# A change to a kernel

A Trainium2 kernel in Tile for eight cores. Each change is traced through the code before it is run; then its result is given, and at the end why.

## The inputs

From the reference program:

~~~python
kernel_name = 'mk_xattn_ffn_d1_seqx_r4_6b7252'
~~~

The reference program's inputs, by name, type and shape, before any split over the cores:

~~~text
x: bfloat16 [2, 512, 1024]
ctx_4096: bfloat16 [2, 1024, 1024]
L0_xattn_x1_scale: bfloat16 [1]
L0_xattn_x1_zp: bfloat16 [1]
L0_xattn_x2_scale: bfloat16 [1]
L0_xattn_x2_zp: bfloat16 [1]
L0_ffn_gate_w: bfloat16 [8, 1024]
L0_ffn_base_w: bfloat16 [1024, 1024]
L0_ffn_base_b: bfloat16 [1024]
L0_ffn_lora_A: bfloat16 [8, 16, 1024]
L0_ffn_lora_B: bfloat16 [8, 1024, 16]
~~~

## The kernel

This version passes the check below.

~~~python
from concourse import bass, mybir
from concourse.libnrt import PhysicalAddress, get_dma_mask_from_physical, logical_to_physical_core_id
from concourse.masks import make_identity
F32 = mybir.dt.float32
BF16 = mybir.dt.bfloat16
F16 = mybir.dt.float16
ALU = mybir.AluOpType
AF = mybir.ActivationFunctionType
ET = mybir.EngineType
P = 128
D = 1024
E = 8
R = 16
EPS = 1e-5
OFF = 1024.0
HALF = 512
def input_shard_spec():
    return {
        "x": ("core_a", ("core_b", "hbm"), None),
        "ctx_4096": ("core_a", None, None),
    }
def _phys(logical, arm):
    return logical_to_physical_core_id(logical % 128, arm.node_id_4, trn_type="TRN2")
def kernel(tc, ins, outs):
    nc = tc.nc
    out = outs[0][:, :, :].flatten_outer_dims()
    x = ins["x"][:, :, :].flatten_outer_dims()
    ctx = ins["ctx_4096"][:, :, :].flatten_outer_dims()
    W = ins["L0_ffn_base_w"][:, :]
    Bv = ins["L0_ffn_base_b"]
    A = ins["L0_ffn_lora_A"][:, :, :].flatten_outer_dims()
    LB, G = ins["L0_ffn_lora_B"][:, :, :], ins["L0_ffn_gate_w"][:, :]
    sc = [ins[f"L0_xattn_{n}"] for n in ("x1_scale", "x1_zp", "x2_scale", "x2_zp")]
    v, s, g, pe, sy = nc.vector, nc.scalar, nc.gpsimd, nc.tensor, nc.sync
    with (
        tc.sbuf_pool(name="const", bufs=1) as cp,
        tc.sbuf_pool(name="work", bufs=1) as wp,
        tc.psum_pool(name="pst", bufs=3) as pst,
        tc.psum_pool(name="psm", bufs=1) as psm,
    ):
        def col(nm, n=1, dt=F32):
            return cp.tile([P, n], dt, name=nm)
        ev = [wp.tile([P, 8, 512], BF16, name=f"ev{h}") for h in range(2)]
        res = [wp.tile([P, 8, 512], BF16, name=f"res{h}") for h in range(2)]
        mine = [wp.tile([P, 512], BF16, name=f"mine{h}") for h in range(2)]
        with (
            tc.manual_schedule(),
            tc.collective(
                replica_groups=[list(range(8))],
                shared_outs=[ev[0][:], ev[1][:], res[0][:], res[1][:]],
                sems=6,
            ) as cc,
        ):
            scal = col("scal", 4, BF16)
            xt = wp.tile([P, D], BF16, name="xt")
            cv = ctx.rearrange("(h p j) n -> p h j n", h=2, j=4)
            ct = [wp.tile([P, 2, D], BF16, name=f"ct{c}") for c in range(4)]
            wsh = wp.tile([P, D], BF16, name="wsh")
            at = wp.tile([P, D], BF16, name="at")
            gt = wp.tile([E, D], BF16, name="gt")
            bvt = wp.tile([1, D], BF16, name="bvt")
            lbt = wp.tile([64, E, 256], BF16, name="lbt")
            for h in range(2):
                sy.dma_start(xt[:, h * HALF : (h + 1) * HALF], x[:, h * HALF : (h + 1) * HALF])
            for i in (2, 3, 0, 1):
                s.dma_start(scal[:, i : i + 1], sc[i][:].rearrange("(a b) -> a b", b=1).broadcast_to([P, 1]))
            for j in range(2):
                sy.dma_start(ct[0][:, j], cv[:, 0, j, :])
            sy.dma_start(ct[1][:], cv[:, 0, 2:4, :])
            pid = nc.sync.partition_id()
            Wv = W.rearrange("(h r q) d -> h r q d", h=2, q=64)
            for h in range(2):
                sy.dma_start(
                    wsh[h * 64 : (h + 1) * 64, :],
                    Wv[h, bass.ds(pid, 1)].rearrange("r q d -> (r q) d"),
                )
            sy.dma_start(ct[2][:], cv[:, 1, 0:2, :])
            sy.dma_start(at[:], A)
            sy.dma_start(gt[:], G)
            sy.dma_start(ct[3][:], cv[:, 1, 2:4, :])
            sy.dma_start(lbt[:], LB.rearrange("e (p j) r -> p e (j r)", j=16))
            sy.dma_start(bvt[:], Bv[:].rearrange("(a b) -> a b", a=1))
            zt = cp.tile([P, HALF], BF16, name="zt")
            v.memset(zt[:], 0.0)
            nhalf = col("nhalf")
            v.memset(nhalf[:], -0.5)
            onesc = col("onesc", 1, F16)
            v.memset(onesc[:], 1.0)
            onesr = cp.tile([1, P], BF16, name="onesr")
            v.memset(onesr[:], 1.0)
            warm = col("warm")
            s.activation(warm[:], nhalf[:], AF.Sigmoid)
            idh = cp.tile([P, P], F16, name="idh")
            make_identity(nc, idh[:])
            idb = cp.tile([P, P], BF16, name="idb")
            v.tensor_copy(idb[:], idh[:])
            o = [psm.tile([P, HALF], F32, name=f"o{h}") for h in range(2)]
            def keep_warm(n):
                for _ in range(n):
                    pe.matmul(o[1][:], zt[:, 0:P], zt[:], start=True, stop=True)
            keep_warm(11)
            st1 = cp.tile([P, 2, 6], F32, name="st1")
            for h in range(2):
                v.bn_stats(st1[:, h, :], xt[:, h * HALF : (h + 1) * HALF])
            mv1 = col("mv1", 2)
            v.bn_aggr(mv1[:], st1[:])
            ve1 = col("ve1")
            g.tensor_scalar(ve1[:], mv1[:, 1:2], 1.0, EPS, op0=ALU.mult, op1=ALU.add)
            rstd1 = col("rstd1")
            g.tensor_tensor(rstd1[:], ve1[:], nhalf[:], op=ALU.pow)
            sf = col("sf", 4)
            v.tensor_copy(sf[:], scal[:])
            rs = col("rs", 4)
            v.reciprocal(rs[:], sf[:])
            zo = col("zo", 4)
            v.tensor_scalar(zo[:], sf[:], OFF, None, op0=ALU.add)
            rs1, z1o, rs2, z2o = rs[:, 0:1], zo[:, 1:2], rs[:, 2:3], zo[:, 3:4]
            q2 = [wp.tile([P, 2, D], F16, name=f"q2_{c}") for c in range(4)]
            def p1(eng, b):
                o_, i_ = q2[b // 2][:, b % 2], ct[b // 2][:, b % 2]
                if eng is s:
                    s.activation(o_, i_, AF.Identity, scale=rs2, bias=z2o)
                else:
                    eng.tensor_scalar(o_, i_, rs2, z2o, op0=ALU.mult, op1=ALU.add)
            y = [psm.tile([P, HALF], F32, name=f"y{h}") for h in range(2)]
            q1 = wp.tile([P, D], F16, name="q1")
            q1T = wp.tile([P, 2, 4, P], F16, name="q1T")
            def p2(b):
                o_ = q2[b // 2][:, b % 2]
                v.tensor_scalar(o_, o_, OFF, OFF + 255.0, op0=ALU.max, op1=ALU.min)
            def mm1(b):
                for h in range(2):
                    pe.matmul(
                        y[h][:],
                        q1T[:, b // 4, b % 4, :],
                        q2[b // 2][:, b % 2, h * HALF : (h + 1) * HALF],
                        start=False,
                        stop=b == 7,
                    )
            p1(s, 0)
            a1 = col("a1")
            v.tensor_mul(a1[:], rstd1[:], rs1)
            nb1 = col("nb1")
            v.tensor_scalar(nb1[:], mv1[:, 0:1], a1[:], z1o, op0=ALU.mult, op1=ALU.subtract)
            nz1 = col("nz1")
            g.tensor_scalar(nz1[:], z1o, -1.0, 0.0, op0=ALU.mult, op1=ALU.add)
            p1(g, 1)
            cs = col("cs")
            g.tensor_mul(cs[:], sf[:, 0:1], sf[:, 2:3])
            rcs = col("rcs")
            g.tensor_mul(rcs[:], rs1, rs2)
            hib = col("hib", 1, BF16)
            g.tensor_copy(hib[:], rcs[:])
            hif = col("hif")
            g.tensor_copy(hif[:], hib[:])
            lof = col("lof")
            g.tensor_sub(lof[:], rcs[:], hif[:])
            Lhi = cp.tile([P, P], BF16, name="Lhi")
            g.tensor_scalar(Lhi[:], idb[:], hif[:], 0.0, op0=ALU.mult, op1=ALU.add)
            Llo = cp.tile([P, P], BF16, name="Llo")
            g.tensor_scalar(Llo[:], idb[:], lof[:], 0.0, op0=ALU.mult, op1=ALU.add)
            ncz = col("ncz")
            g.tensor_mul(ncz[:], cs[:], z2o)
            p1(g, 4)
            Rhi = cp.tile([1, P], BF16, name="Rhi")
            g.tensor_scalar(Rhi[:], onesr[:], hif[0:1], 0.0, op0=ALU.mult, op1=ALU.add)
            Rlo = cp.tile([1, P], BF16, name="Rlo")
            g.tensor_scalar(Rlo[:], onesr[:], lof[0:1], 0.0, op0=ALU.mult, op1=ALU.add)
            ecs = col("ecs")
            g.tensor_mul(ecs[:], rcs[:], rcs[:])
            g.tensor_scalar(ecs[:], ecs[:], EPS, 0.0, op0=ALU.mult, op1=ALU.add)
            tpq = []
            for h in range(2):
                sl = slice(h * HALF, (h + 1) * HALF)
                v.tensor_scalar(q1[:, sl], xt[:, sl], a1[:], nb1[:], op0=ALU.mult, op1=ALU.subtract)
                v.tensor_scalar(q1[:, sl], q1[:, sl], OFF, OFF + 255.0, op0=ALU.max, op1=ALU.min)
                tp = pst.tile([P, 4, P], F16, name="tp")
                for j in range(4):
                    pe.transpose(tp[:, j, :], q1[:, bass.ds(h * HALF + j, P, step=4)], idh[:])
                tpq.append(tp)
            p2(0)
            v.tensor_scalar(q1T[:, 0], tpq[0][:], z1o, None, op0=ALU.subtract)
            s.activation(q1T[:, 1], tpq[1][:], AF.Identity, bias=nz1[:])
            for h in range(2):
                sl = slice(h * HALF, (h + 1) * HALF)
                pe.matmul(y[h][:], Lhi[:], xt[:, sl], start=True, stop=False)
                pe.matmul(y[h][:], Llo[:], xt[:, sl], start=False, stop=False)
            p2(1)
            mm1(0)
            mm1(1)
            tpw = pst.tile([P, 8, P], BF16, name="tp")
            for k in range(8):
                pe.transpose(tpw[:, k, :], wsh[:, k * P : (k + 1) * P], idb[:])
            sh = wp.tile([P, 2, 8, 64], BF16, name="sh")
            p1(v, 2)
            p2(2)
            p1(s, 3)
            for h in range(2):
                s.copy(sh[:, h], tpw[:, :, h * 64 : (h + 1) * 64])
            rsum = psm.tile([P, 1], F32, name="sm")
            for k in range(8):
                pe.matmul(rsum[:], q1T[:, k // 4, k % 4, :], onesc[:], start=k == 0, stop=k == 7)
            mm1(2)
            p2(3)
            mm1(3)
            for h in range(2):
                inc = cc.remote_dma_broadcast_einops(
                    ev[h][:],
                    sh[:, h].rearrange("p k q -> p (k q)"),
                    remote_sem=cc.sems[h],
                    repeat="R p f -> S p R f",
                )
                cc.wait_inc(cc.sems[h], inc, acquire=[ev[h][:]])
            tpa = pst.tile([P, 8, P], BF16, name="tp")
            for k in range(8):
                pe.transpose(tpa[:, k, :], at[:, k * P : (k + 1) * P], idb[:])
            tpg = pst.tile([P, 8, E], BF16, name="tp")
            for k in range(8):
                pe.transpose(tpg[:, k, :], gt[:, k * P : (k + 1) * P], idb[0:E, 0:E])
            AT = wp.tile([P, 8, P + E], BF16, name="AT")
            s.copy(AT[:, :, 0:P], tpa[:])
            s.copy(AT[:, :, P:], tpg[:])
            p1(g, 6)
            p1(v, 5)
            p2(4)
            mm1(4)
            p2(5)
            mm1(5)
            p1(v, 7)
            p2(7)
            p2(6)
            mm1(6)
            mm1(7)
            lb2 = wp.tile([64, 16, E, R], BF16, name="lb2")
            g.tensor_copy(
                lb2[:].rearrange("p j e r -> p e j r"),
                lbt[:].rearrange("p e (j r) -> p e j r", r=R),
            )
            junk = wp.tile([P, HALF], BF16, name="junk")
            ss = col("ss", 2)
            v.tensor_scalar(junk[:], y[0][:], 1.0, None, op0=ALU.mult, op1=ALU.add, accum_out=ss[:, 0:1])
            junk2 = wp.tile([P, HALF], BF16, name="junk2")
            s.activation(junk2[:], y[1][:], AF.Identity, accum_out=ss[:, 1:2])
            nmean = col("nmean")
            v.tensor_scalar(nmean[:], ss[:, 0:1], ss[:, 1:2], -1.0 / D, op0=ALU.add, op1=ALU.mult)
            xn = wp.tile([P, D], BF16, name="xn")
            v.tensor_scalar(xn[:, 0:HALF], y[0][:], nmean[:], None, op0=ALU.add)
            s.activation(xn[:, HALF:], y[1][:], AF.Identity, bias=nmean[:])
            xnT = wp.tile([P, 8, P], BF16, name="xnT")
            keep_warm(5)
            for h in range(2):
                tp = pst.tile([P, 4, P], BF16, name="tp")
                for k in range(4):
                    pe.transpose(tp[:, k, :], xn[:, (h * 4 + k) * P : (h * 4 + k + 1) * P], idb[:])
                v.tensor_copy(xnT[:, h * 4 : h * 4 + 4], tp[:])
                keep_warm(2 - h)
            vv = col("vv", 2)
            for h in range(2):
                s.activation(junk2[:], y[h][:], AF.Square, bias=nmean[:], accum_out=vv[:, h : h + 1])
            vs = col("vs")
            g.tensor_add(vs[:], vv[:, 0:1], vv[:, 1:2])
            g.tensor_scalar(vs[:], vs[:], 1.0 / D, ecs[:], op0=ALU.mult, op1=ALU.add)
            rstd = col("rstd")
            g.tensor_tensor(rstd[:], vs[:], nhalf[:], op=ALU.pow)
            rstd2 = col("rstd2")
            g.tensor_scalar(rstd2[:], rstd[:], 2.0, 0.0, op0=ALU.mult, op1=ALU.add)
            corr = col("corr")
            v.tensor_mul(corr[:], rsum[:], ncz[:])
            ncorr = col("ncorr")
            g.tensor_scalar(ncorr[:], corr[:], -1.0, 0.0, op0=ALU.mult, op1=ALU.add)
            lg = psm.tile([P, P + E], F32, name="sm")
            for k in range(8):
                pe.matmul(lg[:], xnT[:, k, :], AT[:, k, :], start=k == 0, stop=k == 7)
            def mm2(h):
                evv = ev[h][:].rearrange("p r (k q) -> p k r q", q=64)
                for k in range(8):
                    pe.matmul(o[h][:], xnT[:, k, :], evv[:, k], start=k == 0, stop=False)
            top = col("top", 8)
            v.max(top[:], lg[:, P:])
            tsum = col("tsum")
            v.tensor_scalar(tsum[:], top[:, 0:1], top[:, 1:2], -1.0, op0=ALU.add, op1=ALU.mult)
            nb = col("nb")
            v.tensor_mul(nb[:], tsum[:], rstd[:])
            sg = col("sg", E)
            s.activation(sg[:], lg[:, P:], AF.Sigmoid, scale=rstd2[:], bias=nb[:])
            BT = wp.tile([P, D], BF16, name="BT")
            tpb = pst.tile([P, 16, 64], BF16, name="tp")
            for j in range(16):
                pe.transpose(tpb[:, j, :], lb2[:, j].rearrange("p e r -> p (e r)"), idb[0:64, 0:64])
            s.copy(BT[:].rearrange("q (p j) -> q j p", j=16), tpb[:])
            for h in range(2):
                sl = slice(h * HALF, (h + 1) * HALF)
                pe.matmul(y[h][:], Rhi[:], bvt[:, sl], start=False, stop=False, skip_group_check=True)
                pe.matmul(y[h][:], Rlo[:], bvt[:, sl], start=False, stop=True, skip_group_check=True)
            x2b = wp.tile([P, D], F32, name="x2b")
            for h in range(2):
                sl = slice(h * HALF, (h + 1) * HALF)
                s.activation(x2b[:, sl], y[h][:], AF.Identity, scale=cs[:], bias=ncorr[:])
            mm2(0)
            wm = col("wm", E)
            v.scalar_tensor_tensor(wm[:], lg[:, P:], top[:, 1:2], sg[:], op0=ALU.is_ge, op1=ALU.mult)
            wl = cp.tile([P, E, R], BF16, name="wl")
            v.scalar_tensor_tensor(
                wl[:],
                lg[:, 0:P].rearrange("p (e r) -> p e r", r=R),
                2.0,
                wm[:].unsqueeze(2).broadcast_to([P, E, R]),
                op0=ALU.mult,
                op1=ALU.mult,
            )
            tpl = pst.tile([P, P], BF16, name="tp")
            pe.transpose(tpl[:], wl[:].rearrange("p e r -> p (e r)"), idb[:])
            wlT = cp.tile([P, P], BF16, name="wlT")
            v.tensor_copy(wlT[:], tpl[:])
            pe.matmul(o[0][:], wlT[:], BT[:, 0:HALF], start=False, stop=True)
            v.scalar_tensor_tensor(mine[0][:], o[0][:], rstd[:], x2b[:, 0:HALF], op0=ALU.mult, op1=ALU.add)
            mm2(1)
            pe.matmul(o[1][:], wlT[:], BT[:, HALF:], start=False, stop=True)
            v.scalar_tensor_tensor(mine[1][:], o[1][:], rstd[:], x2b[:, HALF:], op0=ALU.mult, op1=ALU.add)
            outv = out.rearrange("(r p) f -> p r f", p=P)
            for arm in tc.SwitchCoreId([ET.Pool, ET.SP]):
                me = arm.logical % 8
                base = arm.logical - me
                if me:
                    dst = _phys(base, arm)
                    mask = get_dma_mask_from_physical(arm.pa.phys, dst)
                    pa = PhysicalAddress.from_phys(dst)
                    for h in range(2):
                        cc.remote_dma(
                            res[h][:, me, :],
                            mine[h][:],
                            remote_sem=cc.sems[2 + 2 * h + (me >= 4)],
                            pid=pa.pnc,
                            routing_id=pa.rid,
                            dma_engine_mask=mask,
                        )
                else:
                    incs = [0, 0]
                    for r in range(1, 8):
                        m = get_dma_mask_from_physical(_phys(base + r, arm), arm.pa.phys)
                        incs[r >= 4] += m.bit_count()
                    for h in range(2):
                        sy.dma_start(outv[:, 0, h * HALF : (h + 1) * HALF], mine[h][:])
                        cc.wait_inc(cc.sems[2 + 2 * h], incs[0], acquire=[res[h][:, 1:4]])
                        sy.dma_start(outv[:, 1:4, h * HALF : (h + 1) * HALF], res[h][:, 1:4])
                    for h in range(2):
                        cc.wait_inc(cc.sems[3 + 2 * h], incs[1], acquire=[res[h][:, 4:8]])
                        sy.dma_start(outv[:, 4:8, h * HALF : (h + 1) * HALF], res[h][:, 4:8])
~~~

## The check

Each version is built for the chip and then run in the instruction-level simulator with its race detector on. The run must end, and the outputs must be finite and agree with the reference within bounds. A version can fail by a data race, a semaphore race, a deadlock, NaN or inf, wrong values, a read of memory that it has not written, or a refusal by the build. The simulator fills memory that was never written with NaN and refuses most reads of bytes that still belong to an earlier tile. Tile gives a tile its slot at its first write; tiles of one tag take their slots in the order in which the code first writes them, while other ready work may be reordered; a deadlock over slots is found when the kernel is built.

## Change 1, to the kernel above

~~~diff
--- before.py
+++ after.py
@@ -14,6 +14,7 @@
 EPS = 1e-5
 OFF = 1024.0
 HALF = 512
+WA = 64 + R + 1
 def input_shard_spec():
     return {
         "x": ("core_a", ("core_b", "hbm"), None),
@@ -28,7 +29,7 @@
     ctx = ins["ctx_4096"][:, :, :].flatten_outer_dims()
     W = ins["L0_ffn_base_w"][:, :]
     Bv = ins["L0_ffn_base_b"]
-    A = ins["L0_ffn_lora_A"][:, :, :].flatten_outer_dims()
+    A = ins["L0_ffn_lora_A"][:, :, :]
     LB, G = ins["L0_ffn_lora_B"][:, :, :], ins["L0_ffn_gate_w"][:, :]
     sc = [ins[f"L0_xattn_{n}"] for n in ("x1_scale", "x1_zp", "x2_scale", "x2_zp")]
     v, s, g, pe, sy = nc.vector, nc.scalar, nc.gpsimd, nc.tensor, nc.sync
@@ -40,7 +41,7 @@
     ):
         def col(nm, n=1, dt=F32):
             return cp.tile([P, n], dt, name=nm)
-        ev = [wp.tile([P, 8, 512], BF16, name=f"ev{h}") for h in range(2)]
+        ev = [wp.tile([P, 8, 8, n], BF16, name=f"ev{h}") for h, n in enumerate((WA, 64))]
         res = [wp.tile([P, 8, 512], BF16, name=f"res{h}") for h in range(2)]
         mine = [wp.tile([P, 512], BF16, name=f"mine{h}") for h in range(2)]
         with (
@@ -55,29 +56,28 @@
             xt = wp.tile([P, D], BF16, name="xt")
             cv = ctx.rearrange("(h p j) n -> p h j n", h=2, j=4)
             ct = [wp.tile([P, 2, D], BF16, name=f"ct{c}") for c in range(4)]
-            wsh = wp.tile([P, D], BF16, name="wsh")
-            at = wp.tile([P, D], BF16, name="at")
-            gt = wp.tile([E, D], BF16, name="gt")
+            ws = [wp.tile([n, D], BF16, name=f"ws{h}") for h, n in enumerate((WA, 64))]
             bvt = wp.tile([1, D], BF16, name="bvt")
             lbt = wp.tile([64, E, 256], BF16, name="lbt")
+            def load_scal(eng, i):
+                eng.dma_start(scal[:, i : i + 1], sc[i][:].rearrange("(a b) -> a b", b=1).broadcast_to([P, 1]))
             for h in range(2):
                 sy.dma_start(xt[:, h * HALF : (h + 1) * HALF], x[:, h * HALF : (h + 1) * HALF])
-            for i in (2, 3, 0, 1):
-                s.dma_start(scal[:, i : i + 1], sc[i][:].rearrange("(a b) -> a b", b=1).broadcast_to([P, 1]))
+            for i in (2, 3):
+                load_scal(s, i)
+            for i in (0, 1):
+                load_scal(g, i)
             for j in range(2):
                 sy.dma_start(ct[0][:, j], cv[:, 0, j, :])
             sy.dma_start(ct[1][:], cv[:, 0, 2:4, :])
             pid = nc.sync.partition_id()
             Wv = W.rearrange("(h r q) d -> h r q d", h=2, q=64)
             for h in range(2):
-                sy.dma_start(
-                    wsh[h * 64 : (h + 1) * 64, :],
-                    Wv[h, bass.ds(pid, 1)].rearrange("r q d -> (r q) d"),
-                )
-            sy.dma_start(ct[2][:], cv[:, 1, 0:2, :])
-            sy.dma_start(at[:], A)
-            sy.dma_start(gt[:], G)
-            sy.dma_start(ct[3][:], cv[:, 1, 2:4, :])
+                sy.dma_start(ws[h][0:64, :], Wv[h, bass.ds(pid, 1)].rearrange("r q d -> (r q) d"))
+            sy.dma_start(ws[0][64 : 64 + R, :], A[bass.ds(pid, 1)].rearrange("e r d -> (e r) d"))
+            sy.dma_start(ws[0][64 + R :, :], G[bass.ds(pid, 1), :])
+            for c in (2, 3):
+                sy.dma_start(ct[c][:], cv[:, 1, (c - 2) * 2 : (c - 2) * 2 + 2, :])
             sy.dma_start(lbt[:], LB.rearrange("e (p j) r -> p e (j r)", j=16))
             sy.dma_start(bvt[:], Bv[:].rearrange("(a b) -> a b", a=1))
             zt = cp.tile([P, HALF], BF16, name="zt")
@@ -93,7 +93,6 @@
             idh = cp.tile([P, P], F16, name="idh")
             make_identity(nc, idh[:])
             idb = cp.tile([P, P], BF16, name="idb")
-            v.tensor_copy(idb[:], idh[:])
             o = [psm.tile([P, HALF], F32, name=f"o{h}") for h in range(2)]
             def keep_warm(n):
                 for _ in range(n):
@@ -104,10 +103,9 @@
                 v.bn_stats(st1[:, h, :], xt[:, h * HALF : (h + 1) * HALF])
             mv1 = col("mv1", 2)
             v.bn_aggr(mv1[:], st1[:])
-            ve1 = col("ve1")
-            g.tensor_scalar(ve1[:], mv1[:, 1:2], 1.0, EPS, op0=ALU.mult, op1=ALU.add)
             rstd1 = col("rstd1")
-            g.tensor_tensor(rstd1[:], ve1[:], nhalf[:], op=ALU.pow)
+            g.scalar_tensor_tensor(rstd1[:], mv1[:, 1:2], EPS, nhalf[:], op0=ALU.add, op1=ALU.pow)
+            v.tensor_copy(idb[:], idh[:])
             sf = col("sf", 4)
             v.tensor_copy(sf[:], scal[:])
             rs = col("rs", 4)
@@ -116,8 +114,8 @@
             v.tensor_scalar(zo[:], sf[:], OFF, None, op0=ALU.add)
             rs1, z1o, rs2, z2o = rs[:, 0:1], zo[:, 1:2], rs[:, 2:3], zo[:, 3:4]
             q2 = [wp.tile([P, 2, D], F16, name=f"q2_{c}") for c in range(4)]
-            def p1(eng, b):
-                o_, i_ = q2[b // 2][:, b % 2], ct[b // 2][:, b % 2]
+            def p1(eng, b, lo=0, hi=D):
+                o_, i_ = q2[b // 2][:, b % 2, lo:hi], ct[b // 2][:, b % 2, lo:hi]
                 if eng is s:
                     s.activation(o_, i_, AF.Identity, scale=rs2, bias=z2o)
                 else:
@@ -125,11 +123,11 @@
             y = [psm.tile([P, HALF], F32, name=f"y{h}") for h in range(2)]
             q1 = wp.tile([P, D], F16, name="q1")
             q1T = wp.tile([P, 2, 4, P], F16, name="q1T")
-            def p2(b):
-                o_ = q2[b // 2][:, b % 2]
+            def p2(b, lo=0, hi=D):
+                o_ = q2[b // 2][:, b % 2, lo:hi]
                 v.tensor_scalar(o_, o_, OFF, OFF + 255.0, op0=ALU.max, op1=ALU.min)
-            def mm1(b):
-                for h in range(2):
+            def mm1(b, hs=(0, 1)):
+                for h in hs:
                     pe.matmul(
                         y[h][:],
                         q1T[:, b // 4, b % 4, :],
@@ -142,11 +140,9 @@
             v.tensor_mul(a1[:], rstd1[:], rs1)
             nb1 = col("nb1")
             v.tensor_scalar(nb1[:], mv1[:, 0:1], a1[:], z1o, op0=ALU.mult, op1=ALU.subtract)
+            p1(g, 1)
             nz1 = col("nz1")
             g.tensor_scalar(nz1[:], z1o, -1.0, 0.0, op0=ALU.mult, op1=ALU.add)
-            p1(g, 1)
-            cs = col("cs")
-            g.tensor_mul(cs[:], sf[:, 0:1], sf[:, 2:3])
             rcs = col("rcs")
             g.tensor_mul(rcs[:], rs1, rs2)
             hib = col("hib", 1, BF16)
@@ -159,16 +155,11 @@
             g.tensor_scalar(Lhi[:], idb[:], hif[:], 0.0, op0=ALU.mult, op1=ALU.add)
             Llo = cp.tile([P, P], BF16, name="Llo")
             g.tensor_scalar(Llo[:], idb[:], lof[:], 0.0, op0=ALU.mult, op1=ALU.add)
+            p1(g, 4)
+            cs = col("cs")
+            g.tensor_mul(cs[:], sf[:, 0:1], sf[:, 2:3])
             ncz = col("ncz")
-            g.tensor_mul(ncz[:], cs[:], z2o)
-            p1(g, 4)
-            Rhi = cp.tile([1, P], BF16, name="Rhi")
-            g.tensor_scalar(Rhi[:], onesr[:], hif[0:1], 0.0, op0=ALU.mult, op1=ALU.add)
-            Rlo = cp.tile([1, P], BF16, name="Rlo")
-            g.tensor_scalar(Rlo[:], onesr[:], lof[0:1], 0.0, op0=ALU.mult, op1=ALU.add)
-            ecs = col("ecs")
-            g.tensor_mul(ecs[:], rcs[:], rcs[:])
-            g.tensor_scalar(ecs[:], ecs[:], EPS, 0.0, op0=ALU.mult, op1=ALU.add)
+            g.tensor_scalar(ncz[:], z2o, cs[:], -1.0, op0=ALU.mult, op1=ALU.mult)
             tpq = []
             for h in range(2):
                 sl = slice(h * HALF, (h + 1) * HALF)
@@ -181,6 +172,22 @@
             p2(0)
             v.tensor_scalar(q1T[:, 0], tpq[0][:], z1o, None, op0=ALU.subtract)
             s.activation(q1T[:, 1], tpq[1][:], AF.Identity, bias=nz1[:])
+            sh = [wp.tile([P, 8, n], BF16, name=f"sh{h}") for h, n in enumerate((WA, 64))]
+            for h, n in enumerate((WA, 64)):
+                tpw = pst.tile([P, 8, n], BF16, name="tp")
+                for k in range(8):
+                    pe.transpose(tpw[:, k, :], ws[h][:, k * P : (k + 1) * P], idb[0:n, 0:n])
+                s.copy(sh[h][:], tpw[:])
+                if h == 0:
+                    p1(s, 3)
+            for h in range(2):
+                inc = cc.remote_dma_broadcast_einops(
+                    ev[h][:].rearrange("p r k q -> p r (k q)"),
+                    sh[h][:].rearrange("p k q -> p (k q)"),
+                    remote_sem=cc.sems[h],
+                    repeat="R p f -> S p R f",
+                )
+                cc.wait_inc(cc.sems[h], inc, acquire=[ev[h][:]])
             for h in range(2):
                 sl = slice(h * HALF, (h + 1) * HALF)
                 pe.matmul(y[h][:], Lhi[:], xt[:, sl], start=True, stop=False)
@@ -188,42 +195,21 @@
             p2(1)
             mm1(0)
             mm1(1)
-            tpw = pst.tile([P, 8, P], BF16, name="tp")
-            for k in range(8):
-                pe.transpose(tpw[:, k, :], wsh[:, k * P : (k + 1) * P], idb[:])
-            sh = wp.tile([P, 2, 8, 64], BF16, name="sh")
-            p1(v, 2)
-            p2(2)
-            p1(s, 3)
-            for h in range(2):
-                s.copy(sh[:, h], tpw[:, :, h * 64 : (h + 1) * 64])
             rsum = psm.tile([P, 1], F32, name="sm")
             for k in range(8):
                 pe.matmul(rsum[:], q1T[:, k // 4, k % 4, :], onesc[:], start=k == 0, stop=k == 7)
+            p1(v, 2)
+            p2(2)
             mm1(2)
             p2(3)
             mm1(3)
-            for h in range(2):
-                inc = cc.remote_dma_broadcast_einops(
-                    ev[h][:],
-                    sh[:, h].rearrange("p k q -> p (k q)"),
-                    remote_sem=cc.sems[h],
-                    repeat="R p f -> S p R f",
-                )
-                cc.wait_inc(cc.sems[h], inc, acquire=[ev[h][:]])
-            tpa = pst.tile([P, 8, P], BF16, name="tp")
-            for k in range(8):
-                pe.transpose(tpa[:, k, :], at[:, k * P : (k + 1) * P], idb[:])
-            tpg = pst.tile([P, 8, E], BF16, name="tp")
-            for k in range(8):
-                pe.transpose(tpg[:, k, :], gt[:, k * P : (k + 1) * P], idb[0:E, 0:E])
-            AT = wp.tile([P, 8, P + E], BF16, name="AT")
-            s.copy(AT[:, :, 0:P], tpa[:])
-            s.copy(AT[:, :, P:], tpg[:])
-            p1(g, 6)
-            p1(v, 5)
+            corr = col("corr")
+            v.tensor_mul(corr[:], rsum[:], ncz[:])
+            p1(s, 5)
             p2(4)
             mm1(4)
+            p1(s, 6, 0, HALF)
+            p1(g, 6, HALF, D)
             p2(5)
             mm1(5)
             p1(v, 7)
@@ -231,78 +217,75 @@
             p2(6)
             mm1(6)
             mm1(7)
+            ecs = col("ecs")
+            g.tensor_mul(ecs[:], rcs[:], rcs[:])
+            g.tensor_scalar(ecs[:], ecs[:], EPS * D, 0.0, op0=ALU.mult, op1=ALU.add)
             lb2 = wp.tile([64, 16, E, R], BF16, name="lb2")
             g.tensor_copy(
                 lb2[:].rearrange("p j e r -> p e j r"),
                 lbt[:].rearrange("p e (j r) -> p e j r", r=R),
             )
-            junk = wp.tile([P, HALF], BF16, name="junk")
+            Rhi = cp.tile([1, P], BF16, name="Rhi")
+            g.tensor_scalar(Rhi[:], onesr[:], hif[0:1], 0.0, op0=ALU.mult, op1=ALU.add)
+            Rlo = cp.tile([1, P], BF16, name="Rlo")
+            g.tensor_scalar(Rlo[:], onesr[:], lof[0:1], 0.0, op0=ALU.mult, op1=ALU.add)
+            junk = wp.tile([P, D], BF16, name="junk")
             ss = col("ss", 2)
-            v.tensor_scalar(junk[:], y[0][:], 1.0, None, op0=ALU.mult, op1=ALU.add, accum_out=ss[:, 0:1])
-            junk2 = wp.tile([P, HALF], BF16, name="junk2")
-            s.activation(junk2[:], y[1][:], AF.Identity, accum_out=ss[:, 1:2])
+            v.tensor_scalar(junk[:, 0:HALF], y[0][:], 1.0, None, op0=ALU.mult, op1=ALU.add, accum_out=ss[:, 0:1])
+            s.activation(junk[:, HALF:], y[1][:], AF.Identity, accum_out=ss[:, 1:2])
             nmean = col("nmean")
             v.tensor_scalar(nmean[:], ss[:, 0:1], ss[:, 1:2], -1.0 / D, op0=ALU.add, op1=ALU.mult)
             xn = wp.tile([P, D], BF16, name="xn")
             v.tensor_scalar(xn[:, 0:HALF], y[0][:], nmean[:], None, op0=ALU.add)
             s.activation(xn[:, HALF:], y[1][:], AF.Identity, bias=nmean[:])
             xnT = wp.tile([P, 8, P], BF16, name="xnT")
-            keep_warm(5)
+            keep_warm(3)
+            BT = wp.tile([P, D], BF16, name="BT")
+            tpb = pst.tile([P, 16, 64], BF16, name="tp")
+            for j in range(16):
+                pe.transpose(tpb[:, j, :], lb2[:, j].rearrange("p e r -> p (e r)"), idb[0:64, 0:64])
             for h in range(2):
                 tp = pst.tile([P, 4, P], BF16, name="tp")
                 for k in range(4):
                     pe.transpose(tp[:, k, :], xn[:, (h * 4 + k) * P : (h * 4 + k + 1) * P], idb[:])
                 v.tensor_copy(xnT[:, h * 4 : h * 4 + 4], tp[:])
-                keep_warm(2 - h)
-            vv = col("vv", 2)
-            for h in range(2):
-                s.activation(junk2[:], y[h][:], AF.Square, bias=nmean[:], accum_out=vv[:, h : h + 1])
-            vs = col("vs")
-            g.tensor_add(vs[:], vv[:, 0:1], vv[:, 1:2])
-            g.tensor_scalar(vs[:], vs[:], 1.0 / D, ecs[:], op0=ALU.mult, op1=ALU.add)
+            vv = col("vv")
+            s.activation(junk[:], xn[:], AF.Square, accum_out=vv[:])
+            rr = col("rr")
+            g.scalar_tensor_tensor(rr[:], vv[:], ecs[:], nhalf[:], op0=ALU.add, op1=ALU.pow)
+            rstd2 = col("rstd2")
+            g.tensor_scalar(rstd2[:], rr[:], 64.0, 0.0, op0=ALU.mult, op1=ALU.add)
             rstd = col("rstd")
-            g.tensor_tensor(rstd[:], vs[:], nhalf[:], op=ALU.pow)
-            rstd2 = col("rstd2")
-            g.tensor_scalar(rstd2[:], rstd[:], 2.0, 0.0, op0=ALU.mult, op1=ALU.add)
-            corr = col("corr")
-            v.tensor_mul(corr[:], rsum[:], ncz[:])
-            ncorr = col("ncorr")
-            g.tensor_scalar(ncorr[:], corr[:], -1.0, 0.0, op0=ALU.mult, op1=ALU.add)
-            lg = psm.tile([P, P + E], F32, name="sm")
-            for k in range(8):
-                pe.matmul(lg[:], xnT[:, k, :], AT[:, k, :], start=k == 0, stop=k == 7)
-            def mm2(h):
-                evv = ev[h][:].rearrange("p r (k q) -> p k r q", q=64)
-                for k in range(8):
-                    pe.matmul(o[h][:], xnT[:, k, :], evv[:, k], start=k == 0, stop=False)
-            top = col("top", 8)
-            v.max(top[:], lg[:, P:])
-            tsum = col("tsum")
-            v.tensor_scalar(tsum[:], top[:, 0:1], top[:, 1:2], -1.0, op0=ALU.add, op1=ALU.mult)
-            nb = col("nb")
-            v.tensor_mul(nb[:], tsum[:], rstd[:])
-            sg = col("sg", E)
-            s.activation(sg[:], lg[:, P:], AF.Sigmoid, scale=rstd2[:], bias=nb[:])
-            BT = wp.tile([P, D], BF16, name="BT")
-            tpb = pst.tile([P, 16, 64], BF16, name="tp")
-            for j in range(16):
-                pe.transpose(tpb[:, j, :], lb2[:, j].rearrange("p e r -> p (e r)"), idb[0:64, 0:64])
-            s.copy(BT[:].rearrange("q (p j) -> q j p", j=16), tpb[:])
+            g.tensor_scalar(rstd[:], rr[:], 32.0, 0.0, op0=ALU.mult, op1=ALU.add)
             for h in range(2):
                 sl = slice(h * HALF, (h + 1) * HALF)
                 pe.matmul(y[h][:], Rhi[:], bvt[:, sl], start=False, stop=False, skip_group_check=True)
                 pe.matmul(y[h][:], Rlo[:], bvt[:, sl], start=False, stop=True, skip_group_check=True)
+            v.tensor_copy(BT[:].rearrange("q (p j) -> q j p", j=16), tpb[:])
             x2b = wp.tile([P, D], F32, name="x2b")
-            for h in range(2):
-                sl = slice(h * HALF, (h + 1) * HALF)
-                s.activation(x2b[:, sl], y[h][:], AF.Identity, scale=cs[:], bias=ncorr[:])
-            mm2(0)
+            s.activation(x2b[:, 0:HALF], y[0][:], AF.Identity, scale=cs[:], bias=corr[:])
+            lg = psm.tile([P, E, R + 1], F32, name="sm")
+            for k in range(8):
+                pe.matmul(lg[:], xnT[:, k, :], ev[0][:, :, k, 64:], start=k == 0, stop=k == 7)
+            def mm2(h, ks):
+                for k in ks:
+                    pe.matmul(o[h][:], xnT[:, k, :], ev[h][:, :, k, 0:64], start=k == 0, stop=False)
+            mm2(0, range(8))
+            top = col("top", 8)
+            v.max(top[:], lg[:, :, R])
+            tsum = col("tsum")
+            v.tensor_scalar(tsum[:], top[:, 0:1], top[:, 1:2], -32.0, op0=ALU.add, op1=ALU.mult)
+            nb = col("nb")
+            v.tensor_mul(nb[:], tsum[:], rr[:])
+            sg = col("sg", E)
+            s.activation(sg[:], lg[:, :, R], AF.Sigmoid, scale=rstd2[:], bias=nb[:])
+            s.activation(x2b[:, HALF:], y[1][:], AF.Identity, scale=cs[:], bias=corr[:])
             wm = col("wm", E)
-            v.scalar_tensor_tensor(wm[:], lg[:, P:], top[:, 1:2], sg[:], op0=ALU.is_ge, op1=ALU.mult)
+            v.scalar_tensor_tensor(wm[:], lg[:, :, R], top[:, 1:2], sg[:], op0=ALU.is_ge, op1=ALU.mult)
             wl = cp.tile([P, E, R], BF16, name="wl")
             v.scalar_tensor_tensor(
                 wl[:],
-                lg[:, 0:P].rearrange("p (e r) -> p e r", r=R),
+                lg[:, :, 0:R],
                 2.0,
                 wm[:].unsqueeze(2).broadcast_to([P, E, R]),
                 op0=ALU.mult,
@@ -314,7 +297,7 @@
             v.tensor_copy(wlT[:], tpl[:])
             pe.matmul(o[0][:], wlT[:], BT[:, 0:HALF], start=False, stop=True)
             v.scalar_tensor_tensor(mine[0][:], o[0][:], rstd[:], x2b[:, 0:HALF], op0=ALU.mult, op1=ALU.add)
-            mm2(1)
+            mm2(1, range(8))
             pe.matmul(o[1][:], wlT[:], BT[:, HALF:], start=False, stop=True)
             v.scalar_tensor_tensor(mine[1][:], o[1][:], rstd[:], x2b[:, HALF:], op0=ALU.mult, op1=ALU.add)
             outv = out.rearrange("(r p) f -> p r f", p=P)
~~~

### Trace

1. The diff, in order.
 - `WA = 64 + R + 1` is 81.
 - `A` stays 3-D.
 - `ev` becomes `[P, 8, 8, 81]` and `[P, 8, 8, 64]`.
 - `wsh`, `at` and `gt` become `ws[0]` `[81, D]` and `ws[1]` `[64, D]`.
 - Two `scal` loads move to gpsimd, and A and G are sliced by `pid`.
 - The `idb` copy moves, and `rstd1` becomes one fused op.
 - `p1`, `p2` and `mm1` gain ranges.
 - Pool work is reordered, and `ncz` takes the sign.
 - `tpw` becomes two tag "tp" tiles, sent earlier; `tpa`, `tpg` and `AT` go.
 - `corr` is earlier, and blocks 5 and 6 change engine.
 - `ecs`, `vv` and `rr` are rescaled; `junk` is widened; `tpb` is moved up.
 - `lg` becomes `[P, E, 17]` in tag "sm" and reads `ev[0]`; `mm2` indexes `ev` directly.

2. Loads. `ws[0]` rows 0–63 come from `Wv[0, pid]`, rows 64–79 from `A[bass.ds(pid, 1)]` (16 rows), and row 80 from G. That makes 81 rows, all written. `ws[1]` has 64 rows, all from `Wv[1, pid]`. Core r therefore sends expert r's A rows and gate row, and the receiver stores them in `ev[0][:, r]`. The `scal` columns 0 and 1 are still written before `v.tensor_copy(sf[:], scal[:])`, and the dependency is tracked through the tile.

3. `idb` is now written after `rstd1`. Its first readers are `Lhi`, `Llo` and the `tpw` transposes, all later in the text. `idh` feeds the q1 transposes as before. This closes.

4. Scale algebra. `rr = (vv + ecs)^-0.5`, with `vv` the sum of squares and `ecs = rcs²·EPS·1024`. The old rstd is `(vv/1024 + rcs²·EPS)^-0.5`, which is 32·rr. `rstd` uses 32.0, `rstd2` uses 64.0, and `tsum` uses -32.0 times `rr`. All agree. `ncz = z2o·cs·-1`, so `corr` equals the old `ncorr`. `Square` of `xn` needs no bias, since `xn` is already centred. The sum differs only by bf16 rounding of `xn`.

5. Quantised blocks. Block 2 goes p1(v), p2, mm1. Block 3 has p1(s) inside the h == 0 trip, then p2(3). Block 4 is p1(g) early. Block 5 is p1(s), then p2(5). Block 6 has columns 0–511 on s and 512–1023 on g, then p2(6) over all 1024. Block 7 is p1(v). Every mm1 follows its p2, so all 8 are covered. The `stop` at b == 7 is last.

6. PSUM. `pst` takes 3 banks; `psm` takes o0, o1, y0, y1 and sm, 5 banks; the total is 8. In tag "tp" the order is tp, tp, tpw0, tpw1, tpb, tp, tp, tpl. tpw1 takes a slot freed by a `q1T` read, and both reads are ahead of it. tpb, tp and tp fill three slots. tpl needs one of them, freed by an `xnT` copy or the `BT` copy, and all of these are written earlier. No cycle. In "sm", `lg` follows `rsum`, whose last reader `corr` is far earlier.

7. `lg` is 8·17·4 = 544 bytes, in one bank. The moving operand `ev[0][:, :, k, 64:]` is 8 by 17, 136 columns, against an output of the same shape. `lg[:, :, R]` gives 8 gate logits, and `lg[:, :, 0:R]` the 128 LoRA values, in (e, r) order. `wl` and `BT` keep that order.

8. Broadcast. `ev[0]` viewed as `p r (k q)` has 648 columns per r, and `sh[0]` has 8·81 = 648. `ev[1]` has 512 against 512. The wait acquires each whole `ev[h]`, and PE reads it afterwards. Sems 0 and 1 are still used once each. Bytes and counts agree.

9. The `tpw` transposes for h = 0: `pe.transpose(tpw[:, k, :], ws[h][:, k * P : (k + 1) * P], idb[0:n, 0:n])` with n = 81 in BF16. Block k starts at element 81k, byte 162k. Does the odd width land correctly? The Trainium skill's PSUM page states that a PE transpose of 2-byte elements writes two slots as one 4-byte word, the one holding the first slot's address. The second slot takes the other half of it whatever its own address, and an unpaired last slot is paired with zero. Even runs starting on 4-byte boundaries land in place.

10. By hand. k = 0 starts at byte 0: slots 0–79 pair properly. Slot 80 goes to element 80, and element 81 becomes 0. k = 1 starts at element 81, byte 162, which is the upper half of word 40. Slot 0 goes to element 81, and slot 1 goes to the lower half, element 80. That overwrites k = 0's gate element with W row 1 of block 1. Slot 2 goes to 83 and slot 3 to 82. The last, slot 80, goes to 161 with zero into 160. k = 2 starts at element 162, byte 324, aligned, and behaves as k = 0. k = 7 starts at element 567, byte 1134, not a multiple of 4, and repeats k = 1.

11. Effect. In odd blocks, read position 0 holds slot 0, position 1 holds slot 3, position 2 holds slot 2, position 3 holds slot 5: odd positions up to 77 hold the slot two above, and position 79 holds zero. In even blocks the gate element is replaced by a W element of the next block. `s.copy(sh[h][:], tpw[:])` sends this to all cores. `mm2(0)` then mixes W columns, and the gate logits are wrong, so top-2 selection is wrong. Every element is finite data or zero, so NaN is not involved. The h = 1 tile has n = 64, starts at 128k bytes, and is clean. The kernel before used widths 128, 64 and 8, all even.

12. Operand legality elsewhere: `g.scalar_tensor_tensor` with pow reads only SBUF, as do the other Pool ops; `corr`, which reads PSUM, is on Vector. The alignment of each 2-byte start holds to its element size, so the element-alignment rule does not refuse byte 162.

13. Weighing. Slots, waits, scaling and indices close. What stands is the 81-wide bf16 transpose, certain on every schedule under the stated word-pair rule and finite in effect. A refusal of the odd start by the build is the second possibility. If the run places each element at its own address, nothing else found would stop it. Wrong values are expected.

Verdict before the run: it gives wrong values (chance of passing: 35 in 100).

### Result

The version was refused by the build.

~~~text
ValueError: I-181: Engine Pool is invalid for TensorScalarPtr instruction. Must be DVE. A scalar_tensor_tensor runs only on the Vector engine (DVE), and the compiler refuses the program. Use nc.vector.scalar_tensor_tensor
~~~

## Trying a fix

The message refuses a `scalar_tensor_tensor` placed on Pool: only the Vector engine runs that form. The change put two on `g`: the fused `rstd1` and the later `rr`; step 12 checked only their memory. Every other `scalar_tensor_tensor` is on `v`. A repair has to supply the add and the power in legal forms. The version before ran `g.tensor_scalar` with an immediate or a pointer, then `g.tensor_tensor` with `ALU.pow`; the same pair keeps the new scaling and engine, without resting on an untried power on Vector. The refusal also hid the fault of steps 9 to 11, whose 81-wide blocks start at odd elements. A pitch of 82 gives each block an aligned start, and the zero paired with slot 80 falls on unread element 81.

~~~diff
--- before.py
+++ after.py
@@ -105,5 +105,7 @@
             v.bn_aggr(mv1[:], st1[:])
             rstd1 = col("rstd1")
-            g.scalar_tensor_tensor(rstd1[:], mv1[:, 1:2], EPS, nhalf[:], op0=ALU.add, op1=ALU.pow)
+            ve1 = col("ve1")
+            g.tensor_scalar(ve1[:], mv1[:, 1:2], 1.0, EPS, op0=ALU.mult, op1=ALU.add)
+            g.tensor_tensor(rstd1[:], ve1[:], nhalf[:], op=ALU.pow)
             v.tensor_copy(idb[:], idh[:])
             sf = col("sf", 4)
@@ -175,8 +177,8 @@
             sh = [wp.tile([P, 8, n], BF16, name=f"sh{h}") for h, n in enumerate((WA, 64))]
             for h, n in enumerate((WA, 64)):
-                tpw = pst.tile([P, 8, n], BF16, name="tp")
+                tpw = pst.tile([P, 8, n + n % 2], BF16, name="tp")
                 for k in range(8):
-                    pe.transpose(tpw[:, k, :], ws[h][:, k * P : (k + 1) * P], idb[0:n, 0:n])
-                s.copy(sh[h][:], tpw[:])
+                    pe.transpose(tpw[:, k, 0:n], ws[h][:, k * P : (k + 1) * P], idb[0:n, 0:n])
+                s.copy(sh[h][:], tpw[:, :, 0:n])
                 if h == 0:
                     p1(s, 3)
@@ -253,5 +255,7 @@
             s.activation(junk[:], xn[:], AF.Square, accum_out=vv[:])
             rr = col("rr")
-            g.scalar_tensor_tensor(rr[:], vv[:], ecs[:], nhalf[:], op0=ALU.add, op1=ALU.pow)
+            vs = col("vs")
+            g.tensor_scalar(vs[:], vv[:], 1.0, ecs[:], op0=ALU.mult, op1=ALU.add)
+            g.tensor_tensor(rr[:], vs[:], nhalf[:], op=ALU.pow)
             rstd2 = col("rstd2")
             g.tensor_scalar(rstd2[:], rr[:], 64.0, 0.0, op0=ALU.mult, op1=ALU.add)
~~~

No `scalar_tensor_tensor` is left on Pool, and both replacement pairs use operand forms that already passed. The two new columns `ve1` and `vs` take little space in SBUF. The padded transpose tile is 8·82·2 = 1312 bytes, within one bank, and the copy never reads its pad column. What remains is a fault that the refusal hid, such as a limit on the 81-row operands, the sliced weight reads or the earlier sends. A pass is more likely than not. Chance of passing: 77 in 100.

The patched version passed the check.

The run confirms that the patched version builds and passes; it was not run on a chip. It cures the refusal and gives up the fusion of add and power at `rstd1` and `rr`; the rest of the change stays. The try speaks of "the fault of steps 9 to 11" as present, but no run had shown it, and none kept the 81-wide tile with the Pool repair, so the pass does not prove that hunk was needed.

## Why change 1 failed

The rule comes from the message: a `scalar_tensor_tensor` belongs on the Vector engine, wherever its operands lie. Which of the two new Pool lines the build met first is not named; likely `rstd1`, the first in the text. Before the change, Pool added the epsilon term in a `tensor_scalar` and took the power in a `tensor_tensor`, so these lines never asked Pool for the fused form.

On a chip. The build refuses this version, so no program exists and nothing reaches a chip.

The trace in hindsight. Step 12 went wrong. It cleared `g.scalar_tensor_tensor` because it "reads only SBUF", testing memory access and never whether Pool runs that instruction. Step 3 passed the `rstd1` line looking only at the position of `idb`, and step 4 checked only the algebra of `rr`. The printed code gave a warning: each `scalar_tensor_tensor` of the kernel before is on `v`, so the new pairing had no precedent. Step 13 forecast wrong values from the transposes, and the only refusal it allowed for was of the odd start, not of an engine.

Steps 9 to 11 named another fault, the 81-wide bf16 transposes. The word-pair rule they cite supports it and their arithmetic recounts correctly, but no run shows it, since the build stopped first. The patched version does not have it: `n + n % 2` gives 82 columns, so the blocks start 164 bytes apart, each on a word, and the zero paired with slot 80 falls in column 81, which `tpw[:, :, 0:n]` does not copy.

To carry over. When a change puts an instruction on an engine, by fusing ops or by moving it, check that this engine runs that instruction at all, apart from whether its operands lie in memory the engine can reach.
